# A change to a kernel

A Trainium2 kernel in raw Bass. Each change is traced through the code before it is run; then its result is given, and at the end why.

## The inputs

From the reference program:

~~~python
kernel_name = 'mk_adaln_ffn_d1_seqx_r2_032373'
_drawn_inputs = setup_inputs
def setup_inputs(seed: int=0):
    np.random.seed(seed)
    _w = jnp.asarray
    def _rec_inputs():
        import jax
        import jax.numpy as jnp
        _rk = jax.random.key(seed)
        x = -0.000125 + 0.9999 * jax.random.normal(jax.random.fold_in(_rk, 1), (2, 2048, 512), jnp.float32)
        _lenS = 2048 - jax.random.randint(jax.random.fold_in(_rk, 7), (2,), 0, max(1, 2048 // 4) + 1, jnp.int32)
        _lenS2 = 2048 - jax.random.randint(jax.random.fold_in(_rk, 8), (2,), 0, max(1, 2048 // 4) + 1, jnp.int32)
        cond_1024 = jax.random.uniform(jax.random.fold_in(_rk, 11), (2, 512), jnp.float32, 0.0, 0.999927)
        return (x, cond_1024)
    x, cond_1024 = _rec_inputs()
    def _L0_cond_setup():
        import jax, jax.numpy as jnp
        import numpy as np
        DT = 0.001
        key = jax.random.key(seed)
        k1, k2 = jax.random.split(key)
        inputs = jax.random.normal(k1, (16, 1024, 512), dtype=jnp.float32)
        initial_state = jax.random.uniform(k2, (16, 512), dtype=jnp.float32)
        return {'inputs': inputs, 'initial_state': initial_state}
    _L0_cond_all = _L0_cond_setup()
    _L0_cond_in = {k: v for k, v in _L0_cond_all.items() if k in ()}
    del _L0_cond_all
    def _L0_ffn_setup():
        import jax, jax.numpy as jnp
        import numpy as np
        B, S, D = (4, 1024, 512)
        N_EXPERTS, EXPERT_SIZE = (16, 128)
        WIDTH = N_EXPERTS * EXPERT_SIZE
        key = jax.random.key(seed)
        k_x, k_w1, k_w2, k_g = jax.random.split(key, 4)
        x = jax.random.normal(k_x, (B, S, D), dtype=jnp.float32)
        w1 = jax.random.normal(k_w1, (D, WIDTH), dtype=jnp.float32) / np.sqrt(D).astype(np.float32)
        b1 = jnp.zeros((WIDTH,), dtype=jnp.float32)
        w2 = jax.random.normal(k_w2, (WIDTH, D), dtype=jnp.float32) / np.sqrt(WIDTH).astype(np.float32)
        b2 = jnp.zeros((D,), dtype=jnp.float32)
        return {'x': x, 'w1': w1, 'b1': b1, 'w2': w2, 'b2': b2}
    _L0_ffn_all = _L0_ffn_setup()
    _L0_ffn_in = {k: v for k, v in _L0_ffn_all.items() if k in ('w1', 'b1', 'w2', 'b2')}
    del _L0_ffn_all
    return {'x': x, 'cond_1024': cond_1024, 'L0_ffn_w1': _L0_ffn_in['w1'], 'L0_ffn_b1': _L0_ffn_in['b1'], 'L0_ffn_w2': _L0_ffn_in['w2'], 'L0_ffn_b2': _L0_ffn_in['b2']}
def setup_inputs(seed=0):
    import zlib
    import numpy as np
    out = dict(_drawn_inputs(seed))
    spreads = {'L0_ffn_b1': (0.0, 0.8), 'L0_ffn_b2': (0.0, 0.8)}
    factors = {}
    for name, (base, spread) in spreads.items():
        noise = np.random.default_rng([zlib.crc32(name.encode()), seed]).standard_normal(out[name].shape)
        drawn = base * np.exp(spread * noise) if base else spread * noise
        out[name] = jnp.asarray(drawn.astype(out[name].dtype))
    for name, factor in factors.items():
        out[name] = (out[name] * factor).astype(out[name].dtype)
    return out
~~~

## The kernel

This version passes the check below. Parts that the changes do not touch are left out, as marked.

~~~python
from contextlib import ExitStack
import numpy as np
import concourse.bass as bass
from concourse import mybir
ALU = mybir.AluOpType
ACT = mybir.ActivationFunctionType
AXIS = mybir.AxisListType
F32 = mybir.dt.float32
BF16 = mybir.dt.bfloat16
I32 = mybir.dt.int32
P = 128
DT = 0.001
PER_DT = float(np.float32(1.0 / float(np.float32(DT))))
def spike_ffn(nc, x, x_turned, cond, cond_cols, w1, w_pairs, b1_cols, b2, out):
    B, S, D = x.shape
    F = w1.shape[1]
    BLK = S // P
    DC = D // P
    FC = F // P
    NE = B * DC
# ... lines 21 to 25 left out
    WQ = 4
# ... lines 27 to 40 left out
    with ExitStack() as ctx:
        def sb(name, shape, dt=F32):
            return ctx.enter_context(nc.sbuf_tensor(name, shape, dt))
        def sem(name):
            return ctx.enter_context(nc.semaphore(name))
# ... lines 46 to 48 left out
        w_sb = sb("w_sb", [P, FC, 2, D])
        w1_sb = sb("w1_sb", [P, DC, F])
        total_two = [sb(f"total_two{b}", [P, TH, D]) for b in range(B)]
        total = [sb(f"total{b}", [P, D]) for b in range(B)]
        block_sum = sb("block_sum", [P, B, DC, P + 1])
        under = [sb(f"under{b}", [P, DC, P]) for b in range(B)]
# ... lines 55 to 58 left out
        block_hot = [sb(f"block_hot{b}", [P, DC, P], BF16) for b in range(B)]
        block_hot_t = [sb(f"block_hot_t{b}", [P, DC, P], BF16) for b in range(B)]
        token_under = sb("token_under", [P, NE, BLK + 1], BF16)
        token_hot = sb("token_hot", [P, NE, BLK], BF16)
# ... lines 63 to 70 stand in the diff
        ones_b = sb("ones_b", [P, P], BF16)
        upper_b = sb("upper_b", [P, P], BF16)
        up_to = sb("up_to", [P, P])
        ones = sb("ones", [P, P])
        token_keep = sb("token_keep", [P, DC * BLK], BF16)
        b1_col = sb("b1_col", [P, FC])
        relu_b1 = sb("relu_b1", [P, FC])
        minus_relu_b1 = sb("minus_relu_b1", [P, FC])
        start_c = sb("start_c", [P, NE])
        goal = sb("goal", [P, 2, NE])
        half_ulp = sb("half_ulp", [P, 2, NE])
        start_t = sb("start_t", [P, 2, NE])
        below = sb("below", [P, 2, NE])
        theta_p = sb("theta_p", [P, 2, NE])
        theta_q = sb("theta_q", [P, 2, NE])
        theta_c = sb("theta_c", [P, 2, NE])
        theta = sb("theta", [P, 2, NE])
        theta_sum = sb("theta_sum", [P, 2, NE])
        part_i = sb("part_i", [P, 1], I32)
        strip_i = sb("strip_i", [P, 1], I32)
        strip_first = sb("strip_first", [P, 1])
        name_i = sb("name_i", [P, P + 1], I32)
        name_f = sb("name_f", [P, P + 1])
        block_name = name_f[:, 0:P]
        slot_name = name_f[:, 1:P + 1]
        sixteen_i = sb("sixteen_i", [P, NE], I32)
        sixteen_f = sb("sixteen_f", [P, NE])
# ... lines 98 to 111 stand in the diff
        none_far = sb("none_far", [P, 1])
        from_general = sb("from_general", [P, 1], I32)
        general_x = sb("general_x", [P, D])
# ... lines 115 to 125 stand in the diff
        w2_sb = w_sb[:, :, 1, :]
        hidden = [w_sb[:, m // 4, 0, m % 4 * P:(m % 4 + 1) * P] for m in range(FC)]
        table_row = [w_sb[:, 4 + c, 0, :] for c in range(DC)]
# ... lines 129 to 138 left out
        own_near = again[:, 9, :].bitcast(I32)
# ... lines 140 to 143 left out
        own_at_i = sb("own_at_i", [P, 1], I32)
        own_token = sb("own_token", [P, 1])
        is_last = sb("is_last", [P, 1])
        ps_turn = psum("ps_turn")
        ps_met = psum("ps_met")
        ps_small = psum("ps_small")
        ps_idle = psum("ps_idle")
        ps_table = [psum(f"ps_table{c}") for c in range(DC)]
# ... lines 152 to 165 stand in the diff
        const_ready = sem("const_ready")
        ones_ready = sem("ones_ready")
        pool_step = sem("pool_step")
        dve_step = sem("dve_step")
# ... lines 170 to 175 left out
        table_summed = sem("table_summed")
        table_rows_ready = sem("table_rows_ready")
# ... lines 178 to 180 left out
        sums_ready = sem("sums_ready")
# ... lines 182 to 185 left out
        sixteen_got = [sem(f"sixteen_got{b}") for b in range(B)]
# ... lines 187 to 190 left out
        tokens_counted = sem("tokens_counted")
        general_run = sem("general_run")
# ... lines 193 to 199 stand in the diff
        general_got = sem("general_got")
        odd_ready = sem("odd_ready")
        checks_summed = sem("checks_summed")
        redo_ready = sem("redo_ready")
        strip_first_ready = sem("strip_first_ready")
        strips_summed = sem("strips_summed")
# ... lines 206 to 215 stand in the diff
        row_ready = sem("row_ready")
        singles_scattered = sem("singles_scattered")
# ... lines 218 to 232 left out
        def over(ap, n):
            return ap.rearrange("p (t o) -> p t o", o=1).to_broadcast([P, ap.shape[1], n])
        def along(ap, m):
            return ap.rearrange("p (o k) -> p o k", o=1).to_broadcast([P, m, ap.shape[1]])
        def own(b):
            return slice(b * DC, (b + 1) * DC)
# ... lines 239 to 242 left out
        def _(sp):
            def load_pair(m):
                sp.dma_start(w_sb[:, m, :, :], w_pairs[m * P:(m + 1) * P, :, :]).then_inc(w_in[m], 16)
            def load_x(h):
                b, half = h // XH, h % XH
                tokens = slice(half * TH, (half + 1) * TH)
                sp.dma_start(x_sb[b][:, tokens, :], x_blk[b, :, tokens, :]).then_inc(x_in[b][half], 16)
            sp.dma_start(w_sb[:, 0, 0, :], w_pairs[0:P, 0, :]).then_inc(w_in[0], 16)
            sp.dma_start(w_sb[:, 0, 1, :], w_pairs[0:P, 1, :]).then_inc(w2_first_in, 16)
            load_pair(1)
            sp.dma_start(start_c[:, :], cond_cols).then_inc(start_in, 16)
# ... lines 254 to 267 left out
            load_x(14)
            load_x(15)
# ... lines 270 to 278 stand in the diff
            for b, q in ((0, 0), (0, 1), (0, 2), (0, 3), (1, 3), (1, 0), (1, 2), (1, 1)):
                store_idle(b, q)
            for b in range(B):
                sp.wait_ge(idle_stored[b], 16 * XQ)
            sp.wait_ge(singles_scattered, 16 * NE)
            sp.wait_ge(general_scattered, 16)
        @block.gpsimd
        def _(pool):
            steps = [0]
            def chain(ins):
                steps[0] += 1
                ins.then_inc(pool_step, 1)
                pool.wait_ge(pool_step, steps[0])
            chain(pool.memset(ones[:, :], 1.0))
            pool.sem_inc(ones_ready, 1)
# ... lines 294 to 296 left out
            pool.iota(part_i[:, :], pattern=[[1, 1]], base=0, channel_multiplier=1).then_inc(const_ready, 1)
            pool.iota(name_i[:, :], pattern=[[1, P + 1]], base=0, channel_multiplier=0).then_inc(const_ready, 1)
            pool.iota(sixteen_i[:, :], pattern=[[P * P, NE]], base=0, channel_multiplier=P).then_inc(const_ready, 1)
            pool.affine_select(out=up_to[:, :], in_=ones[:, :], compare_op=ALU.is_ge, fill=0.0, base=0,
# ... lines 301 to 304 left out
            pool.affine_select(out=ident_b[:, :], in_=ident_b[:, :], compare_op=ALU.not_equal, fill=1.0, base=0,
                               pattern=[[-1, P]], channel_multiplier=1).then_inc(const_ready, 1)
# ... lines 307 to 319 stand in the diff
                                        compute_op=ALU.add).then_inc(singles_scattered, 16)
            def add_idle(b, begin, end):
                for t in range(begin, end):
# ... lines 323 to 330 stand in the diff
            for b in range(B):
                if b == 1:
                    pool.wait_ge(general_listed, 1)
                    pool.indirect_dma_start(out=general_x[:, :], out_offset=None, in_=x_rows,
                                            in_offset=bass.IndirectOffsetOnAxis(ap=from_general[:, :], axis=0)
                                            ).then_inc(general_got, 16)
                pool.wait_ge(idle_stored[b], 16 * XQ)
                for c in range(DC):
                    col = b * DC + c
                    pool.wait_ge(table_rows_ready, c + 1)
                    add_row(to_single[:, col:col + 1], table_row[c])
# ... lines 342 to 344 left out
            pool.indirect_dma_start(out=out_rows, out_offset=bass.IndirectOffsetOnAxis(ap=to_general[:, :], axis=0),
                                    in_=new_row, in_offset=None, bounds_check=last_row, oob_is_err=False
                                    ).then_inc(general_scattered, 16)
# ... lines 348 to 353 stand in the diff
                    with pool.Fori(1, redo) as tile:
                        pool.wait_ge(again_at_ready, tile + b * BLK)
                        pool.sem_inc(passed, 1)
                        pool.indirect_dma_start(out=own_x, out_offset=None, in_=x_rows,
                                                in_offset=bass.IndirectOffsetOnAxis(ap=own_at_i[:, :], axis=0)
                                                ).then_inc(again_got, 16)
                        pool.wait_ge(again_row_ready, tile + b * BLK)
                        pool.sem_inc(passed, 1)
                        pool.indirect_dma_start(out=out_rows,
                                                out_offset=bass.IndirectOffsetOnAxis(ap=own_at_i[:, :], axis=0),
                                                in_=own_row, in_offset=None, bounds_check=last_row,
                                                oob_is_err=False).then_inc(again_scattered, 16)
                        pool.wait_ge(again_scattered, tile * 16 + b * BLK * 16)
                        pool.sem_inc(passed, 1)
                    pool.sem_inc(passed, 1)
                pool.sem_inc(passed, 1)
        @block.scalar
        def _(act):
            steps = [0]
            def chain(ins):
                steps[0] += 1
                ins.then_inc(act_step, 1)
                act.wait_ge(act_step, steps[0])
# ... lines 377 to 382 left out
            def copy_blocks(b):
                act.wait_ge(blocks_turned, b + 1)
                act.activation(block_hot_t[b][:, :, :], ps_small[:, :].rearrange("p (c k) -> p c k", c=DC),
                               ACT.Copy).then_inc(blocks_copied, 1)
            def copy_sums(b):
                act.wait_ge(blocks_compared, b + 1)
                act.activation(block_sum[:, b, :, 1:P + 1], ps_turn[:, :].rearrange("p (c k) -> p c k", c=DC),
                               ACT.Copy).then_inc(sums_ready, 1)
# ... lines 391 to 399 left out
            for m in range(2, FC):
                table_chunk(m, slice(0, D))
# ... lines 402 to 408 left out
            act.activation(idle_base[:, :], ps_idle[:, :], ACT.Copy).then_inc(strips_copied, 1)
            act.wait_ge(idle_summed, 1)
            act.activation(idle_row[:, :], ps_idle[:, :], ACT.Copy).then_inc(idle_copied, 1)
            copy_blocks(1)
            def relu_hidden(m, summed, count, ready):
# ... lines 414 to 423 stand in the diff
                for b in range(B):
                    with act.Fori(1, redo) as tile:
                        act.wait_ge(again_spk_turned, tile + b * BLK)
                        act.activation(spk_t[:, :, :], ps_small[:, :].rearrange("p (c k) -> p c k", c=DC),
                                       ACT.Copy).then_inc(again_spk_copied, 1)
                        for m in range(FC):
                            relu_hidden(m, again_hidden_summed, tile * FC + (b * BLK * FC - FC + m + 1),
                                        again_hidden_ready)
                    act.sem_inc(passed, 1)
                act.sem_inc(passed, 1)
            act.sem_inc(passed, 1)
        @block.vector
        def _(dve):
            steps = [0]
            def chain(ins):
                steps[0] += 1
                ins.then_inc(dve_step, 1)
                dve.wait_ge(dve_step, steps[0])
# ... lines 442 to 444 left out
            for n in range(2):
                dve.memset(goal[:, n, :], n + 1.0)
# ... lines 447 to 455 stand in the diff
                dve.tensor_scalar(minus_relu_b1[:, :], b1_col[:, :], -1.0, 0.0, ALU.mult, ALU.min).then_inc(b1_ready, 1)
                dve.wait_ge(w_in[0], 16)
                weights = table_hidden[:, 0, 0:P]
                chain(dve.tensor_scalar(weights, weights, PER_DT, b1_col[:, 0:1], ALU.mult, ALU.add))
# ... lines 460 to 462 left out
            def idle_by_hand(m):
# ... lines 464 to 467 left out
                step = dve.scalar_tensor_tensor(out=idle_part[:, :], in0=w2_sb[:, m, :], scalar=relu_b1[:, m:m + 1],
                                                in1=idle_part[:, :], op0=ALU.mult, op1=ALU.add)
# ... lines 470 to 473 left out
            def rise_levels():
# ... lines 475 to 478 left out
                dve.tensor_scalar(theta_p[:, :, :], below[:, :, :], -(1.0 - 2.0 ** -24), None, ALU.mult)
                chain(dve.tensor_scalar(theta_q[:, :, :], below[:, :, :], -1.0, None, ALU.mult))
                chain(dve.scalar_tensor_tensor(out=theta[:, :, :], in0=theta_q[:, :, :], scalar=2.0 ** -24 * (1 + 2.0 ** -10),
                                               in1=theta_q[:, :, :], op0=ALU.mult, op1=ALU.add))
                for guess in (theta_q, theta_p):
                    chain(dve.tensor_tensor(theta_c[:, :, :], guess[:, :, :], start_t[:, :, :], ALU.add))
                    chain(dve.tensor_tensor(theta_c[:, :, :], theta_c[:, :, :], goal[:, :, :], ALU.is_ge))
                    chain(dve.copy_predicated(theta[:, :, :], theta_c[:, :, :].bitcast(I32), guess[:, :, :]))
                chain(dve.tensor_scalar(theta_sum[:, :, :], theta[:, :, :], PER_DT, None, ALU.mult))
                chain(dve.tensor_scalar(theta_c[:, 0, :], theta[:, 0, :], 0.0, NEVER, ALU.is_le, ALU.mult))
                chain(dve.tensor_tensor(theta_sum[:, 0, :], theta_sum[:, 0, :], theta_c[:, 0, :], ALU.add))
            def names():
                dve.wait_ge(const_ready, 3)
                chain(dve.tensor_copy(name_f[:, :], name_i[:, :]))
                chain(dve.tensor_copy(sixteen_f[:, :], sixteen_i[:, :]))
                chain(dve.tensor_scalar(strip_i[:, :], part_i[:, :], STRIP - 1, None, ALU.bitwise_and))
                dve.tensor_scalar(strip_first[:, :], strip_i[:, :], 0.0, None, ALU.is_equal).then_inc(strip_first_ready, 1)
            def block_totals(b, begin, end):
                for h in range(begin, end):
# ... lines 498 to 507 left out
            def find_blocks(b):
                mine = own(b)
                dve.wait_ge(totals_summed, b + 1)
                chain(dve.tensor_tensor(under[b][:, :, :], ps_turn[:, :].rearrange("p (c k) -> p c k", c=DC),
                                        over(theta_sum[:, 0, mine], P), ALU.is_lt))
                dve.sem_inc(blocks_compared, 1)
                chain(dve.tensor_reduce(blocks_under[:, mine], under[b][:, :, :], AXIS.X, ALU.add))
                dve.scalar_tensor_tensor(out=sixteen_at[:, mine], in0=blocks_under[:, mine], scalar=float(P - 1),
                                         in1=sixteen_f[:, mine], op0=ALU.min, op1=ALU.add).then_inc(sixteen_listed, 1)
            def find_sums(b):
                mine = own(b)
                dve.wait_ge(sums_ready, b + 1)
                chain(dve.scalar_tensor_tensor(out=under[b][:, :, :], in0=under[b][:, :, :], scalar=DT,
                                               in1=block_sum[:, b, :, 1:P + 1], op0=ALU.mult, op1=ALU.mult))
                chain(dve.tensor_reduce(sum_at[:, mine], under[b][:, :, :], AXIS.X, ALU.max))
# ... lines 523 to 528 stand in the diff
                dve.wait_ge(sixteen_got[b], 16 * DC)
                chain(dve.tensor_scalar(flat, flat, 0.0, DT, ALU.max, ALU.mult))
                chain(dve.tensor_tensor_scan(climb[:, mine, :].rearrange("p e t -> p (e t)"), token_keep[:, :], flat, 0.0,
                                             ALU.mult, ALU.add))
                chain(dve.tensor_tensor(climb[:, mine, :], climb[:, mine, :], over(sum_at[:, mine], BLK), ALU.add))
                chain(dve.tensor_tensor(token_under[:, mine, 1:BLK], climb[:, mine, 0:BLK - 1],
                                        over(theta[:, 0, mine], BLK - 1), ALU.is_lt))
                chain(dve.tensor_tensor(token_hot[:, mine, :], token_under[:, mine, 0:BLK], token_under[:, mine, 1:BLK + 1],
                                        ALU.subtract))
                dve.sem_inc(token_ready, 1)
            def find_general(b):
                dve.wait_ge(tokens_counted, b + 1)
                chain(dve.tensor_scalar(many[b][:, :], ps_counts[b], 1.5, None, ALU.is_gt))
                chain(dve.tensor_tensor_scan(many_run[b][:, :], ones[:, 0:BLK], many[b][:, :], 0.0, ALU.mult, ALU.add))
                chain(dve.tensor_copy(grid[b][:, BLK:2 * BLK], ps_counts[b]))
                dve.sem_inc(general_run, 1)
            def number_general(b):
                dve.wait_ge(general_before, b + 1)
                chain(dve.scalar_tensor_tensor(out=grid[b][:, 0:BLK], in0=many_run[b][:, :], scalar=ps_before[b],
                                               in1=many[b][:, :], op0=ALU.add, op1=ALU.mult))
                dve.sem_inc(general_numbered, 1)
            def find_slots(b):
# ... lines 551 to 607 stand in the diff
                tokens = x_sb[b][:, begin:end, :]
                last = dve.tensor_tensor(tokens, tokens, along(ps_idle[:, :], end - begin), ALU.add)
                if end % TQ == 0:
                    last.then_inc(idle_added[b][end // TQ - 1], 1)
# ... lines 612 to 637 left out
            pick_blocks(1)
            find_general(0)
# ... lines 640 to 663 stand in the diff
            chain(dve.tensor_tensor(general_x[:, :], general_x[:, :], b2_row[:, :], ALU.add))
            dve.wait_ge(out_summed, 1)
            dve.tensor_tensor(new_row, ps_out[:, :], general_x[:, :], ALU.add).then_inc(row_ready, 1)
# ... lines 667 to 670 left out
            def round_down(to, sums):
                loop_chain(dve.tensor_copy(own_near, sums))
                loop_chain(dve.tensor_tensor(to, own_near, sums, ALU.is_gt))
                loop_chain(dve.tensor_tensor(to, own_near, to, ALU.subtract))
            def again_spikes(b, tile):
                dve.sem_inc(again_at_ready, 1)
# ... lines 677 to 687 left out
                dve.sem_inc(again_spk_ready, 1)
# ... lines 689 to 694 left out
                dve.sem_inc(again_row_ready, 1)
# ... lines 696 to 702 left out
            with dve.If(redo > 1):
                dve.wait_ge(again_init_in, 16)
                for b in range(B):
# ... lines 706 to 719 left out
                    dve.sem_inc(passed, 1)
                dve.sem_inc(passed, 1)
            dve.sem_inc(passed, 1)
        @block.tensor
        def _(pe):
# ... lines 725 to 728 left out
            def table_part(m, begin, end):
                if m == 0 and end == 1:
                    pe.wait_ge(first_columns_ready, 1)
                else:
                    pe.wait_ge(table_hidden_ready, parts_ready(m, end))
                if m == 0:
                    pe.wait_ge(w2_first_in, 16)
                for c in range(begin, end):
                    last = pe.matmul(ps_table[c][:, :], table_hidden[:, m, c * P:(c + 1) * P], w2_sb[:, m, :],
                                     start=(m == 0), stop=(m == FC - 1))
                if end == DC:
                    last.then_inc(table_summed, 1)
# ... lines 741 to 760 left out
            def sum_totals(b):
                pe.wait_ge(totals_ready, b + 1)
                if b > 0:
                    pe.wait_ge(sums_ready, b)
                else:
                    pe.wait_ge(const_ready, 4)
                for c in range(DC):
                    last = pe.matmul(ps_turn[:, c * P:(c + 1) * P], total[b][:, c * P:(c + 1) * P], up_to[:, :],
                                     start=True, stop=True)
                last.then_inc(totals_summed, 1)
            def turn_blocks(b):
# ... lines 772 to 776 left out
                for c in range(DC):
                    last = pe.matmul(ps_small[:, c * P:(c + 1) * P], block_hot[b][:, c, :], ident_b[:, :], start=True, stop=True)
                last.then_inc(blocks_turned, 1)
            def count_tokens(b):
                pe.wait_ge(token_ready, b + 1)
                for c in range(DC):
                    last = pe.matmul(ps_counts[b], block_hot[b][:, c, :], token_hot[:, b * DC + c, :],
                                     start=(c == 0), stop=(c == DC - 1))
                last.then_inc(tokens_counted, 1)
            def count_before(b):
                pe.wait_ge(general_run, b + 1)
                pe.wait_ge(const_ready, 7)
                last = pe.matmul(ps_before[b], upper_b[:, :], many_run[b][:, BLK - 1:BLK], start=True, stop=(b == 0))
                if b > 0:
                    last = pe.matmul(ps_before[b], ones_b[:, :], many_run[0][:, BLK - 1:BLK], start=False, stop=True)
                last.then_inc(general_before, 1)
            def give_back(b):
                pe.wait_ge(general_numbered, b + 1)
                pe.wait_ge(blocks_copied, b + 1)
# ... lines 796 to 810 stand in the diff
                        pe.wait_ge(ready, base + m - 1)
                    for c in range(DC):
                        last = pe.matmul(ps_hidden[m % 2][:, 0:P], w1_sb[:, c, m * P:(m + 1) * P],
                                         spk_t[:, c, :], start=(c == 0), stop=(c == DC - 1))
                    yield last
            def second_layer(ready, base):
                for m in range(FC):
                    pe.wait_ge(ready, base + m + 1)
                    last = pe.matmul(ps_out[:, :], hidden[m], w2_sb[:, m, :], start=(m == 0), stop=(m == FC - 1))
                return last
            pe.wait_ge(ones_ready, 1)
            for _ in range(WARM):
                pe.matmul(ps_small[:, 0:P], ones[:, :], ones[:, :], start=True, stop=True)
# ... lines 824 to 833 left out
            table_part(10, 0, 3)
            sum_totals(1)
            table_part(10, 3, DC)
            table_part(11, 0, 3)
            turn_blocks(0)
            table_part(11, 3, DC)
            count_tokens(0)
            add_strips(0, FC - BY_HAND + 1)
            count_before(0)
            table_part(12, 0, 1)
# ... lines 844 to 871 stand in the diff
                    for c in range(DC):
                        last = pe.transpose(ps_met[:, c * P:(c + 1) * P], block_sum[:, b, c, 1:P + 1], ident[:, :])
                    last.then_inc(again_turned, 1)
                    with pe.Fori(1, redo) as tile:
                        pe.wait_ge(again_spk_ready, tile + b * BLK)
                        for c in range(DC):
                            last = pe.transpose(ps_small[:, c * P:(c + 1) * P], own_spk[:, c * P:(c + 1) * P], ident[:, :])
                        last.then_inc(again_spk_turned, 1)
                        pe.wait_ge(again_spk_copied, tile + b * BLK)
                        base = tile * FC + (b * BLK * FC - FC)
                        for last in first_layer(again_hidden_ready, base):
                            last.then_inc(again_hidden_summed, 1)
                        second_layer(again_hidden_ready, base).then_inc(again_out_summed, 1)
                    pe.sem_inc(passed, 1)
                pe.sem_inc(passed, 1)
            pe.sem_inc(passed, 1)
def kernel(**inputs):
# ... lines 889 to 891 left out
    x, cond, w1, b1, w2, b2 = (np.asarray(inputs[n]) for n in (
        "x", "cond_1024", "L0_ffn_w1", "L0_ffn_b1", "L0_ffn_w2", "L0_ffn_b2"))
    B, S, D = x.shape
# ... lines 895 to 913 left out
~~~

## The check

Each version is built for the chip and then run in the instruction-level simulator with its race detector on. The run must end, and the outputs must be finite and agree with the reference within bounds. A version can fail by a data race, a semaphore race, a deadlock, NaN or inf, wrong values, a read of memory that it has not written, or a refusal by the build. The simulator fills memory that was never written with NaN and refuses most reads of bytes that still belong to an earlier tile.

## Change 1, to the kernel above

~~~diff
--- before.py
+++ after.py
@@ -63,8 +63,13 @@
         many = [sb(f"many{b}", [P, BLK]) for b in range(B)]
         many_run = [sb(f"many_run{b}", [P, BLK], BF16) for b in range(B)]
         grid = [sb(f"grid{b}", [P, 2 * BLK], BF16) for b in range(B)]
-        member = [sb(f"member{b}", [P, DC, P], BF16) for b in range(B)]
-        facts = sb("facts", [P, NE, 3], BF16)
+        member_run = [sb(f"member_run{b}", [P, DC], BF16) for b in range(B)]
+        place_hot = [sb(f"place_hot{b}", [P, DC, P], BF16) for b in range(B)]
+        facts_high = sb("facts_high", [P, NE, 3], BF16)
+        facts_low = sb("facts_low", [P, NE, 3], BF16)
+        w1_at = [sb(f"w1_at{b}", [P, 1], I32) for b in range(B)]
+        place_fact = [sb(f"place_fact{b}", [P, 2]) for b in range(B)]
+        place_slot = [sb(f"place_slot{b}", [P, P]) for b in range(B)]
         spk_t = sb("spk_t", [P, DC, P])
         ident = sb("ident", [P, P])
         ident_b = sb("ident_b", [P, P], BF16)
@@ -98,14 +103,13 @@
         blocks_under = sb("blocks_under", [P, NE])
         sum_at = sb("sum_at", [P, NE])
         sixteen_at = sb("sixteen_at", [P, NE], I32)
-        batch_row = sb("batch_row", [P, NE])
         rates = sb("rates", [P, NE, BLK])
         climb = sb("climb", [P, NE, BLK])
-        tokens_under = sb("tokens_under", [P, NE])
         slot_part = sb("slot_part", [P, DC, BLK])
         count_part = sb("count_part", [P, NE, BLK])
         met = sb("met", [P, NE])
-        slot = sb("slot", [P, NE])
+        is_member = sb("is_member", [P, NE])
+        place = sb("place", [P, NE])
         row_at = sb("row_at", [P, NE])
         not_single = sb("not_single", [P, NE])
         to_single = sb("to_single", [P, NE], I32)
@@ -115,11 +119,10 @@
         to_general = sb("to_general", [P, 1], I32)
         over_two = sb("over_two", [P, NE])
         under_zero = sb("under_zero", [P, NE])
-        checks = sb("checks", [P, 2])
+        checks = sb("checks", [P, 4])
         slot_count = sb("slot_count", [P, 1])
-        slot_place = sb("slot_place", [P, 2])
         slot_row = sb("slot_row", [P, 1])
-        crowd = sb("crowd", [P, 1])
+        crowd = sb("crowd", [P, 4])
         redo_f = sb("redo_f", [P, 1])
         redo_i = sb("redo_i", [P, 1], I32)
         table_hidden = w_sb[:, :, 0, :]
@@ -152,14 +155,18 @@
         ps_counts = [ps_met[:, b * BLK:(b + 1) * BLK] for b in range(B)]
         ps_before = [ps_met[:, 2 * BLK + b:2 * BLK + b + 1] for b in range(B)]
         ps_back = ps_met[:, 4 * BLK:4 * BLK + NE * 2 * BLK].rearrange("p (e k) -> p e k", e=NE)
-        ps_rows = ps_met[:, 4 * BLK + NE * 2 * BLK:4 * BLK + NE * 2 * BLK + 3]
+        ps_rows = ps_met[:, 4 * BLK + NE * 2 * BLK:4 * BLK + NE * 2 * BLK + 2]
+        ps_members = [ps_turn[:, b:b + 1] for b in range(B)]
+        ps_places = [ps_turn[:, (b + 1) * BLK:(b + 1) * BLK + 3] for b in range(B)]
+        w1_got_rows = [w1_sb[:, b, :] for b in range(B)]
         ps_hidden = [ps_turn, ps_small]
         ps_out = ps_table[0]
         ps_checks = ps_table[DC - 1]
         x_in = [[sem(f"x_in{b}_{h}") for h in range(XH)] for b in range(B)]
         w_in = [sem(f"w_in{m}") for m in range(FC)]
         w2_first_in = sem("w2_first_in")
-        w1_in = [sem(f"w1_in{i}") for i in range(WQ)]
+        w1_in = sem("w1_in")
+        w1_got = [sem(f"w1_got{b}") for b in range(B)]
         start_in = sem("start_in")
         b1_in = sem("b1_in")
         b2_in = sem("b2_in")
@@ -193,7 +200,12 @@
         general_before = sem("general_before")
         general_numbered = sem("general_numbered")
         given_back = sem("given_back")
-        members_ready = sem("members_ready")
+        members_counted = sem("members_counted")
+        members_before = sem("members_before")
+        places_ready = sem("places_ready")
+        places_summed = sem("places_summed")
+        places_listed = sem("places_listed")
+        slots_placed = sem("slots_placed")
         rows_summed = sem("rows_summed")
         singles_listed = sem("singles_listed")
         general_listed = sem("general_listed")
@@ -206,10 +218,8 @@
         strips_copied = sem("strips_copied")
         idle_summed = sem("idle_summed")
         idle_copied = sem("idle_copied")
-        adding = sem("adding")
         idle_added = [[sem(f"idle_added{b}_{q}") for q in range(XQ)] for b in range(B)]
         idle_stored = [sem(f"idle_stored{b}") for b in range(B)]
-        spk_ready = sem("spk_ready")
         hidden_summed = sem("hidden_summed")
         hidden_ready = sem("hidden_ready")
         out_summed = sem("out_summed")
@@ -270,9 +280,6 @@
             for m in range(11, FC):
                 load_pair(m)
             sp.dma_start(b2_row[:, :], b2.rearrange("(o d) -> o d", o=1).to_broadcast([P, D])).then_inc(b2_in, 16)
-            for i in range(WQ):
-                part = slice(i * (F // WQ), (i + 1) * (F // WQ))
-                sp.dma_start(w1_sb[:, :, part], w1.rearrange("(c p) f -> p c f", p=P)[:, :, part]).then_inc(w1_in[i], 16)
             def store_idle(b, q):
                 sp.wait_ge(idle_added[b][q], 1)
                 sp.dma_start(out_blk[b, :, piece(q), :], x_sb[b][:, piece(q), :]).then_inc(idle_stored[b], 16)
@@ -307,13 +314,18 @@
             pool.affine_select(out=upper_b[:, :], in_=ones_b[:, :], compare_op=ALU.is_gt, fill=0.0, base=0,
                                pattern=[[1, P]], channel_multiplier=-1).then_inc(const_ready, 1)
             last_row = pool.to_reg(ROWS - 1)
-            for b in range(B):
+            def get_sixteens(b):
                 pool.wait_ge(sixteen_listed, b + 1)
                 for c in range(DC):
                     col = b * DC + c
                     pool.indirect_dma_start(out=rates[:, col, :], out_offset=None, in_=x_sixteen,
                                             in_offset=bass.IndirectOffsetOnAxis(ap=sixteen_at[:, col:col + 1], axis=0)
                                             ).then_inc(sixteen_got[b], 16)
+            def get_w1(b):
+                pool.wait_ge(places_listed, b + 1)
+                pool.indirect_dma_start(out=w1_got_rows[b], out_offset=None, in_=w1,
+                                        in_offset=bass.IndirectOffsetOnAxis(ap=w1_at[b][:, :], axis=0)
+                                        ).then_inc(w1_got[b], 16)
             def add_row(to, row):
                 pool.indirect_dma_start(out=out_rows, out_offset=bass.IndirectOffsetOnAxis(ap=to, axis=0),
                                         in_=row, in_offset=None, bounds_check=last_row, oob_is_err=False,
@@ -323,8 +335,11 @@
                     last = pool.tensor_tensor(x_sb[b][:, t, :], x_sb[b][:, t, :], idle_row[:, :], ALU.add)
                     if t % TQ == TQ - 1:
                         last.then_inc(idle_added[b][t // TQ], 1)
+            get_sixteens(0)
+            get_sixteens(1)
+            get_w1(0)
             pool.wait_ge(idle_copied, 1)
-            pool.wait_ge(adding, 1)
+            get_w1(1)
             add_idle(1, 12, 16)
             add_idle(1, 8, 12)
             pool.wait_ge(singles_listed, 1)
@@ -348,6 +363,7 @@
             with pool.If(redo > 1):
                 pool.wait_ge(singles_scattered, 16 * NE)
                 pool.wait_ge(general_scattered, 16)
+                pool.dma_start(w1_sb[:, :, :], w1.rearrange("(c p) f -> p c f", p=P)).then_inc(w1_in, 16)
                 pool.dma_start(own_init, cond.rearrange("(o b) d -> o b d", o=1).to_broadcast([P, B, D])).then_inc(
                     again_init_in, 16)
                 for b in range(B):
@@ -414,10 +430,12 @@
                 act.wait_ge(summed, count)
                 act.activation(hidden[m], ps_hidden[m % 2][:, 0:P], ACT.Relu,
                                bias=b1_col[:, m:m + 1], scale=PER_DT).then_inc(ready, 1)
+            act.wait_ge(table_summed, FC)
+            act.activation(table_row[0], ps_table[0][:, :], ACT.Copy).then_inc(table_rows_ready, 1)
             for m in range(FC):
                 relu_hidden(m, hidden_summed, m + 1, hidden_ready)
-                if 1 <= m <= DC:
-                    act.activation(table_row[m - 1], ps_table[m - 1][:, :], ACT.Copy).then_inc(table_rows_ready, 1)
+                if 1 <= m < DC:
+                    act.activation(table_row[m], ps_table[m][:, :], ACT.Copy).then_inc(table_rows_ready, 1)
             act.wait_ge(redo_ready, 1)
             redo = redo_count(act)
             with act.If(redo > 1):
@@ -447,9 +465,11 @@
                 dve.memset(half_ulp[:, n, :], (n + 1.0) * 2.0 ** -25)
             dve.memset(token_under[:, :, 0:1], 1.0)
             dve.memset(token_under[:, :, BLK:BLK + 1], 0.0)
-            dve.memset(facts[:, :, 0:1], 1.0)
+            dve.memset(facts_low[:, :, 1:2], 0.0)
+            for c in range(DC):
+                dve.memset(facts_high[:, :, 0:1].rearrange("p (b c) o -> p b c o", b=B)[:, :, c:c + 1, :], float(c * P))
             for b in range(B):
-                dve.memset(batch_row[:, own(b)], float(b * S))
+                dve.memset(place_fact[b][:, 0:1], 1.0)
             chain(dve.memset(block_sum[:, :, :, 0:1], 0.0))
             def first_columns():
                 dve.wait_ge(b1_in, 16)
@@ -523,6 +543,8 @@
             def pick_blocks(b):
                 dve.tensor_tensor(block_hot[b][:, :, :], over(blocks_under[:, own(b)], P), along(block_name, DC),
                                   ALU.is_equal).then_inc(blocks_picked, 1)
+                chain(dve.tensor_scalar(facts_high[:, own(b), 2:3].rearrange("p e o -> p (e o)"), blocks_under[:, own(b)],
+                                        float(BLK), float(b * S), ALU.mult, ALU.add))
             def find_tokens(b):
                 mine = own(b)
                 flat = rates[:, mine, :].rearrange("p e t -> p (e t)")
@@ -551,57 +573,62 @@
                 mine = own(b)
                 dve.wait_ge(given_back, b + 1)
                 chain(dve.tensor_tensor(slot_part[:, :, :], ps_back[:, mine, 0:BLK], token_hot[:, mine, :], ALU.mult))
-                chain(dve.tensor_reduce(slot[:, mine], slot_part[:, :, :], AXIS.X, ALU.add))
-            def first_spikes():
-                chain(dve.tensor_tensor(spk_t[:, :, :], over(slot[:, own(0)], P), along(slot_name, DC), ALU.is_equal))
-            def second_spikes():
-                for c in range(DC):
-                    last = dve.scalar_tensor_tensor(out=spk_t[:, c, :], in0=slot_name, scalar=slot[:, DC + c:DC + c + 1],
-                                                    in1=spk_t[:, c, :], op0=ALU.is_equal, op1=ALU.add)
-                    if c < DC - 1:
-                        last.then_inc(dve_step, 1)
-                steps[0] += DC - 1
-                last.then_inc(spk_ready, 1)
+                with nc.allow_low_precision(reason="whole numbers that the type holds"):
+                    chain(dve.tensor_reduce(facts_high[:, mine, 1:2].rearrange("p e o -> p (e o)"), slot_part[:, :, :],
+                                            AXIS.X, ALU.add))
+            def count_members(b):
+                mine = own(b)
+                chain(dve.tensor_scalar(is_member[:, mine], facts_high[:, mine, 1:2].rearrange("p e o -> p (e o)"), 0.5, None,
+                                        ALU.is_gt))
+                chain(dve.tensor_tensor_scan(member_run[b][:, :], ones[:, 0:DC], is_member[:, mine], 0.0, ALU.mult, ALU.add))
+                dve.sem_inc(members_counted, 1)
+                with nc.allow_low_precision(reason="whole numbers that the type holds"):
+                    chain(dve.tensor_reduce(facts_low[:, mine, 2:3].rearrange("p e o -> p (e o)"),
+                                            token_under[:, mine, 1:BLK], AXIS.X, ALU.add))
+            def place_members(b):
+                mine = own(b)
+                dve.wait_ge(members_before, b + 1)
+                chain(dve.scalar_tensor_tensor(out=place[:, mine], in0=member_run[b][:, :], scalar=ps_members[b],
+                                               in1=is_member[:, mine], op0=ALU.add, op1=ALU.mult))
+                chain(dve.tensor_tensor(place_hot[b][:, :, :], over(place[:, mine], P), along(slot_name, DC), ALU.is_equal))
+                dve.sem_inc(places_ready, 1)
+            def list_places(b):
+                dve.wait_ge(places_summed, b + 1)
+                dve.tensor_copy(w1_at[b][:, :], ps_places[b][:, 0:1]).then_inc(places_listed, 1)
+                dve.tensor_copy(place_fact[b][:, 1:2], ps_places[b][:, 2:3])
+                dve.tensor_scalar(place_slot[b][:, :], slot_name, ps_places[b][:, 1:2], None, ALU.is_equal).then_inc(
+                    slots_placed, 1)
             def list_singles():
                 chain(dve.tensor_tensor(count_part[:, :, :], ps_back[:, :, BLK:2 * BLK], token_hot[:, :, :], ALU.mult))
                 chain(dve.tensor_reduce(met[:, :], count_part[:, :, :], AXIS.X, ALU.add))
-                chain(dve.tensor_reduce(tokens_under[:, :], token_under[:, :, 1:BLK], AXIS.X, ALU.add))
-                chain(dve.scalar_tensor_tensor(out=row_at[:, :], in0=blocks_under[:, :], scalar=float(BLK),
-                                               in1=tokens_under[:, :], op0=ALU.mult, op1=ALU.add))
+                chain(dve.tensor_tensor(row_at[:, :], facts_high[:, :, 2:3].rearrange("p e o -> p (e o)"),
+                                        facts_low[:, :, 2:3].rearrange("p e o -> p (e o)"), ALU.add))
                 chain(dve.tensor_scalar(not_single[:, :], met[:, :], 1.0, FAR, ALU.not_equal, ALU.mult))
-                chain(dve.tensor_tensor(row_at[:, :], row_at[:, :], batch_row[:, :], ALU.add))
                 dve.tensor_tensor(to_single[:, :], row_at[:, :], not_single[:, :], ALU.add).then_inc(singles_listed, 1)
-            def find_members():
-                for b in range(B):
-                    chain(dve.tensor_tensor(member[b][:, :, :], over(slot[:, own(b)], P), along(slot_name, DC), ALU.is_equal))
-                    chain(dve.tensor_scalar(facts[:, own(b), 1:2].rearrange("p e o -> p (e o)"), blocks_under[:, own(b)],
-                                            float(b * P), None, ALU.add))
-                chain(dve.tensor_copy(facts[:, :, 2:3].rearrange("p e o -> p (e o)"), tokens_under[:, :]))
-                dve.sem_inc(members_ready, 1)
             def find_odd():
                 dve.tensor_tensor(over_two[:, :].rearrange("p (b c) -> p b c", b=B), block_sum[:, :, :, P],
                                   theta_sum[:, 1, :].rearrange("p (b c) -> p b c", b=B), ALU.is_ge)
-                chain(dve.tensor_scalar(under_zero[:, :], start_c[:, :], 0.0, None, ALU.is_lt))
-                chain(dve.tensor_tensor(over_two[:, :], over_two[:, :], under_zero[:, :], ALU.add))
-                chain(dve.tensor_reduce(checks[:, 1:2], over_two[:, :], AXIS.X, ALU.add))
+                chain(dve.tensor_scalar(under_zero[:, :], start_c[:, :], 0.0, float(2 * P), ALU.is_lt, ALU.mult))
+                chain(dve.scalar_tensor_tensor(out=over_two[:, :], in0=over_two[:, :], scalar=float(2 * P), in1=under_zero[:, :],
+                                               op0=ALU.mult, op1=ALU.add))
+                chain(dve.tensor_reduce(checks[:, 3:4], over_two[:, :], AXIS.X, ALU.add))
             def count_crowd():
                 chain(dve.tensor_tensor(checks[:, 0:1], many_run[0][:, BLK - 1:BLK], many_run[1][:, BLK - 1:BLK], ALU.add))
+                for b in range(B):
+                    chain(dve.tensor_copy(checks[:, b + 1:b + 2], member_run[b][:, DC - 1:DC]))
                 dve.sem_inc(odd_ready, 1)
             def list_general():
                 dve.wait_ge(rows_summed, 1)
                 chain(dve.tensor_scalar(slot_count[:, :], ps_rows[:, 0:1], 1.0, None, ALU.max))
                 chain(dve.reciprocal(slot_count[:, :], slot_count[:, :]))
-                chain(dve.tensor_scalar(slot_place[:, :], ps_rows[:, 1:3], slot_count[:, 0:1], None, ALU.mult))
+                chain(dve.tensor_scalar(slot_row[:, :], ps_rows[:, 1:2], slot_count[:, 0:1], None, ALU.mult))
                 chain(dve.tensor_scalar(none_far[:, :], ps_rows[:, 0:1], 0.5, FAR, ALU.is_lt, ALU.mult))
-                chain(dve.scalar_tensor_tensor(out=slot_row[:, :], in0=slot_place[:, 0:1], scalar=float(BLK),
-                                               in1=slot_place[:, 1:2], op0=ALU.mult, op1=ALU.add))
                 dve.tensor_copy(from_general[:, :], slot_row[:, :])
                 dve.tensor_tensor(to_general[:, :], slot_row[:, :], none_far[:, :], ALU.add).then_inc(general_listed, 1)
             def judge():
                 dve.wait_ge(checks_summed, 1)
-                chain(dve.tensor_scalar(crowd[:, :], ps_checks[:, 0:1], P + 0.5, None, ALU.is_gt))
-                chain(dve.tensor_tensor(redo_f[:, :], ps_checks[:, 1:2], crowd[:, :], ALU.add))
-                chain(dve.tensor_scalar(redo_f[:, :], redo_f[:, :], 0.5, float(BLK), ALU.is_gt, ALU.mult))
+                chain(dve.tensor_scalar(crowd[:, :], ps_checks[:, 0:4], P + 0.5, float(BLK), ALU.is_gt, ALU.mult))
+                chain(dve.tensor_reduce(redo_f[:, :], crowd[:, :], AXIS.X, ALU.max))
                 dve.tensor_scalar(redo_i[:, :], redo_f[:, :], 1.0, None, ALU.add).then_inc(redo_ready, 1)
             def add_idle(b, begin, end):
                 dve.wait_ge(idle_copied, 1)
@@ -640,24 +667,26 @@
             find_sums(1)
             number_general(0)
             find_slots(0)
-            first_spikes()
+            count_members(0)
+            place_members(0)
             find_tokens(1)
+            list_places(0)
             find_general(1)
             number_general(1)
             find_slots(1)
-            second_spikes()
-            dve.sem_inc(adding, 1)
+            count_members(1)
+            place_members(1)
+            list_places(1)
             add_idle(0, 0, 4)
             add_idle(0, 4, 8)
             add_idle(0, 8, 12)
+            list_singles()
             add_idle(0, 12, 16)
-            list_singles()
-            find_members()
-            add_idle(1, 0, 4)
             find_odd()
             count_crowd()
+            add_idle(1, 0, 4)
+            add_idle(1, 4, 8)
             list_general()
-            add_idle(1, 4, 8)
             judge()
             dve.wait_ge(general_got, 16)
             dve.wait_ge(b2_in, 16)
@@ -796,15 +825,41 @@
                 for c in range(DC):
                     last = pe.matmul(ps_back[:, b * DC + c, :], block_hot_t[b][:, c, :], grid[b][:, :], start=True, stop=True)
                 last.then_inc(given_back, 1)
+            def count_members(b):
+                pe.wait_ge(members_counted, b + 1)
+                pe.wait_ge(sums_ready, B)
+                pe.matmul(ps_members[b], upper_b[:, :], member_run[b][:, DC - 1:DC], start=True, stop=True).then_inc(
+                    members_before, 1)
+            def sum_places(b):
+                pe.wait_ge(places_ready, b + 1)
+                for facts in (facts_high, facts_low):
+                    for c in range(DC):
+                        last = pe.matmul(ps_places[b], place_hot[b][:, c, :], facts[:, b * DC + c, :],
+                                         start=(facts is facts_high and c == 0), stop=(facts is facts_low and c == DC - 1))
+                last.then_inc(places_summed, 1)
             def sum_rows():
-                pe.wait_ge(members_ready, 1)
-                for e in range(NE):
-                    last = pe.matmul(ps_rows, member[e // DC][:, e % DC, :], facts[:, e, :], start=(e == 0), stop=(e == NE - 1))
+                pe.wait_ge(singles_listed, 1)
+                for b in range(B):
+                    last = pe.matmul(ps_rows, place_slot[b][:, :], place_fact[b][:, :], start=(b == 0), stop=(b == B - 1))
                 last.then_inc(rows_summed, 1)
+            def general_first(m):
+                if m >= 2:
+                    pe.wait_ge(hidden_ready, m - 1)
+                for b in range(B):
+                    last = pe.matmul(ps_hidden[m % 2][:, 0:P], w1_got_rows[b][:, m * P:(m + 1) * P], place_slot[b][:, :],
+                                     start=(b == 0), stop=(b == B - 1))
+                last.then_inc(hidden_summed, 1)
+            def general_second(m):
+                if m == 0:
+                    pe.wait_ge(table_rows_ready, 1)
+                pe.wait_ge(hidden_ready, m + 1)
+                last = pe.matmul(ps_out[:, :], hidden[m], w2_sb[:, m, :], start=(m == 0), stop=(m == FC - 1))
+                if m == FC - 1:
+                    last.then_inc(out_summed, 1)
             def sum_checks():
                 pe.wait_ge(odd_ready, 1)
                 pe.wait_ge(table_rows_ready, DC)
-                pe.matmul(ps_checks[:, 0:2], ones[:, :], checks[:, :], start=True, stop=True).then_inc(checks_summed, 1)
+                pe.matmul(ps_checks[:, 0:4], ones[:, :], checks[:, :], start=True, stop=True).then_inc(checks_summed, 1)
             def first_layer(ready, base):
                 for m in range(FC):
                     if m >= 2:
@@ -844,28 +899,39 @@
             join_strips()
             give_back(0)
             turn_blocks(1)
-            table_part(12, 1, DC)
+            table_part(12, 1, 2)
+            count_members(0)
+            table_part(12, 2, 3)
+            sum_places(0)
+            table_part(12, 3, DC)
             count_tokens(1)
             table_part(13, 0, 1)
             count_before(1)
             table_part(13, 1, 2)
             give_back(1)
-            table_part(13, 2, DC)
+            table_part(13, 2, 3)
+            count_members(1)
+            table_part(13, 3, DC)
+            sum_places(1)
             table_chunk(14)
             table_chunk(15)
-            pe.wait_ge(spk_ready, 1)
-            for i in range(WQ):
-                pe.wait_ge(w1_in[i], 16)
-            for m, last in enumerate(first_layer(hidden_ready, 0)):
-                last.then_inc(hidden_summed, 1)
-                if m == 11:
+            pe.wait_ge(slots_placed, B)
+            for b in range(B):
+                pe.wait_ge(w1_got[b], 16)
+            general_first(0)
+            general_first(1)
+            for m in range(FC):
+                general_second(m)
+                if m + 2 < FC:
+                    general_first(m + 2)
+                if m == 5:
                     sum_rows()
-            sum_checks()
-            second_layer(hidden_ready, 0).then_inc(out_summed, 1)
+                    sum_checks()
             pe.wait_ge(redo_ready, 1)
             redo = redo_count(pe)
             with pe.If(redo > 1):
                 pe.wait_ge(row_ready, 1)
+                pe.wait_ge(w1_in, 16)
                 for b in range(B):
                     for c in range(DC):
                         pe.transpose(ps_turn[:, c * P:(c + 1) * P], block_sum[:, b, c, 0:P], ident[:, :])
~~~

### Trace

1. The diff, hunk by hunk.
 - Buffers: `member` and `facts` go. `member_run`, `place_hot`, `facts_high`, `facts_low` (`[P, NE, 3]`, BF16), `w1_at`, `place_fact` and `place_slot` arrive.
 - Small tiles: `slot`, `tokens_under`, `batch_row` and `slot_place` go. `is_member` and `place` arrive. `checks` and `crowd` become 4 wide.
 - PSUM views: `ps_rows` shrinks to 2 columns. `ps_members` (columns 0, 1) and `ps_places` (16:19, 32:35) are placed in `ps_turn`.
 - Semaphores: `w1_in` becomes one semaphore, and `w1_got`, `members_counted`, `members_before`, `places_ready`, `places_summed`, `places_listed` and `slots_placed` are new. `adding`, `spk_ready` and `members_ready` go.
 - sp: the w1 load goes.
 - pool: `get_sixteens`, `get_w1`, and the full w1 load inside the redo branch.
 - act: `table_row[0]` is copied before the hidden loop.
 - dve: fact memsets, `pick_blocks`, `count_members`, `place_members`, `list_places`, new checks, new order.
 - pe: `count_members`, `sum_places`, `general_first`, `general_second`, new order.

2. PSUM sharing in `ps_turn`. Could `count_members(0)` overwrite block sums that are still needed? It waits `pe.wait_ge(sums_ready, B)`, so both ACT copies have completed. DVE's `find_blocks` reads of the bank come before `blocks_compared`, on which those copies wait. PE's `sum_places(0)` waits `places_ready` 1, which DVE raises after its chained read of `ps_members[0]`. PE's `count_members(1)` waits `members_counted` 2, raised after `list_places(0)` in DVE order; the chained operations of `find_tokens(1)` and `find_general(1)` lie between. `general_first(0)` waits `slots_placed` 2. The bank is handed over in turn.

3. Accumulation bits in that bank. By the Trainium skill's PSUM page, a first matmul clears the bits of its whole bank and quadrants. `sum_places` issues eight matmuls in a row, the first with `start=True`, and no other `ps_turn` group opens between them. The earlier finished columns keep their data. In `general_first`, each m has two matmuls back to back, and m and m+1 use different banks. `sum_rows` and `sum_checks` at m=5 use `ps_met` and `ps_table[3]`, not `ps_table[0]`, which holds the open second-layer group. This closes.

4. Deadlock by order. PE blocks at `sum_places(0)` until DVE's `place_members(0)`, which needs `members_before` 1 from the preceding PE step; DVE reaches it before `find_tokens(1)`. `count_tokens(1)` then follows DVE's `list_places(0)`. At m=5 `sum_rows` waits `singles_listed`, which `list_singles` raises after three idle pieces, and those need only `idle_copied`. `sum_checks` waits `odd_ready`, raised before `list_general` waits for `rows_summed`, and `table_rows_ready` 4, reached after ACT's m=3. Pool's `get_w1(1)` waits `places_listed` 2, raised before DVE needs anything from Pool's additions. No cycle appears.

5. ACT and `ps_out`. `table_row[0]` is copied after `table_summed` 16, and `general_second(0)` waits `table_rows_ready` 1 before starting in `ps_table[0]`. Rows 1 to 3 go out at m=1, 2 and 3. For hidden tiles, `general_first(2)` waits `hidden_ready` 1, so ps bank 0 has been read; `general_first(15)` waits 14. The counts match.

6. The facts, column by column. `sum_places` multiplies `place_hot[b][:, c, :]` by `facts[:, b * DC + c, :]`, all three columns, for `facts_high` and then `facts_low`. The writers of `facts_high` are: column 0, `float(c * P)` through the rearranged memset; column 1, the reduction in `find_slots`; column 2, `blocks_under * BLK + b * S` in `pick_blocks`. All three have a writer before `sum_places(b)`: the set-up memsets, `pick_blocks(b)` and `find_slots(b)`. The values fit BF16: column 0 is at most 384, and column 2 is a multiple of 16 no greater than 4096.

7. The same for `facts_low`. Column 1 has `dve.memset(facts_low[:, :, 1:2], 0.0)`. Column 2 has the reduction in `count_members` into `facts_low[:, mine, 2:3]`. Which line writes `facts_low[:, :, 0:1]`? Column 0 of the high part is the chunk base c·128, so the low part should carry the partition number. The set-up hunk has only the column 1 memset. `names()` is printed whole and writes `name_f`, `sixteen_f`, `strip_i` and `strip_first`. The iotas printed for Pool fill `part_i`, `name_i` and `sixteen_i`.

8. Could a left-out line write it? `facts_low` is declared by the diff; a line shared with the version before the change could not use that name, where it does not exist. No view aliases it either, since the buffer is its own `sb(...)` allocation. Every added line naming it is listed above: declaration, column 1 memset, column 2 reduction, the column 2 read in `list_singles`, and the tuple and the `stop` test in `sum_places`. Column 0 is therefore never written.

9. Follow one read. For b=0, c=0 the fifth matmul of `sum_places(0)` reads `facts_low[:, 0, 0:3]`: 128 partitions of column 0 hold the fill value NaN. Zeros in `place_hot` do not hide it, because 0 times NaN is NaN, so every slot of `ps_places[0][:, 0:1]` becomes NaN. `list_places(0)` copies it to the int32 `w1_at[0]`, and Pool's `get_w1(0)` uses that as row indices into `w1`, with no `bounds_check`. This happens on every input and every schedule, and the first event is the read of unwritten SBUF bytes by PE.

10. Remaining places, briefly. `place_fact` column 0 is set to 1.0 and column 1 by `list_places`; the `sum_rows` wait on `singles_listed` follows it. In the redo branch `w1_sb` is reloaded after `general_scattered`, which depends on the output sum and so on all first-layer reads; PE waits `w1_in`. `crowd` compares each column with 128.5, and `checks[:, 3]` carries multiples of 256. These close.

11. Weighing. Ordering, bank hand-over and semaphore counts hold on the printed lines. One fault is certain: column 0 of `facts_low` is consumed without a writer. The forecast is a failure by a read of never-written memory, whose NaN would next reach the gather indices; a report as NaN on the way is the nearest alternative.

Verdict before the run: it reads memory that it has not written, or goes out of bounds (chance of passing: 3 in 100).

### Result

The version read memory that it had not written, or went out of bounds.

~~~text
RuntimeError: Attempt to read data for sbuf tensor facts_low (id: 38) accessed memory that's partially uninitialized
~~~

## Trying a fix

Steps 7 to 9 found this fault: the message's `facts_low` is the operand whose column 0 has no writer. A repair has to supply the partition number in each of its `NE` entries; `names()` fits, since it already waits for the iota that fills `part_i`.

~~~diff
--- before.py
+++ after.py
@@ -512,4 +512,5 @@
                 chain(dve.tensor_copy(name_f[:, :], name_i[:, :]))
                 chain(dve.tensor_copy(sixteen_f[:, :], sixteen_i[:, :]))
+                chain(dve.tensor_copy(facts_low[:, :, 0:1], along(part_i[:, :], NE)))
                 chain(dve.tensor_scalar(strip_i[:, :], part_i[:, :], STRIP - 1, None, ALU.bitwise_and))
                 dve.tensor_scalar(strip_first[:, :], strip_i[:, :], 0.0, None, ALU.is_equal).then_inc(strip_first_ready, 1)
~~~

Column 0 becomes 0 to 127, exact in BF16; with `c * P` it sums to the row of `w1`, at most 511. The copy is chained on DVE before `places_ready`, and `const_ready` 3 already guards `part_i`. It adds no buffer, and `chain` counts its own step. The risks are the broadcast view of a one-column tile and a later fault in the new gather or PSUM hand-overs that this read hid; neither shows on the printed lines. Chance of passing: 87 in 100.

The patched version passed the check.

The run confirms that a chained copy of `part_i` into column 0 of `facts_low` is enough for the check; the patched version was not run on a chip. It cures the fault by writing the value that was missing, and gives up nothing of the change beyond one small DVE operation. That `names()` runs before `place_members(0)` rests on a call in left-out lines. The printed lines show no other place to mend.

## Why change 1 failed

The rule that decides the case is the check's: a plain matmul may not read memory that the run has not written. Before the change, one table `facts` had a writer for each of its three columns, all ahead of `members_ready`, on which `sum_rows` waited. A chip would be harmed too (not run): by the code, leftover bytes would enter `w1_at`, which indexes `w1` without `bounds_check`.

The trace in hindsight. The forecast was right. Steps 7 to 9 decided it.

Step 2 is false in "the chained operations of `find_tokens(1)` and `find_general(1)` lie between": `find_tokens(1)` comes before `list_places(0)`. `find_general(1)`, `number_general(1)` and `find_slots(1)` do lie between, so its conclusion stands.

Step 4 is false in "`count_tokens(1)` then follows DVE's `list_places(0)`": it waits `token_ready` 2, raised at the end of `find_tokens(1)`, before `list_places(0)`. No cycle results.

The NaN indices of step 9 were not reached, since the run stopped at the read. The patched version's pass met no fault in the shared bank, the order of waits or the semaphore counts.

To carry over. When a change splits a fact table into high and low parts that one matmul reads whole, list a writer for every column of each part before the first read, and check that the two parts add up to the intended index.
